# A change to a kernel

A Trainium2 kernel in raw Bass. Each change is traced through the code before it is run; then its result is given, and at the end why.

## The inputs

From the reference program:

~~~python
kernel_name = 'mk_cond_resid_d2_seqx_r8_a7a738'
~~~

The reference program's inputs, by name, type and shape:

~~~text
x: float32 [32, 128, 128]
condB_tauraws: float32 [32]
cond_256: float32 [32, 32]
condB_bn2: float32 [32]
cond_1024: float32 [32, 128]
itok_Sx32_0_1023: int32 [128, 32]
condB_uprev: float32 [32]
mask_SxS_bk0: bool [128, 128]
mask_Sx32_bk1: bool [128, 32]
L0_cond_tau_ctx: float32 []
L0_cond_Wg: float32 [128, 256]
L0_cond_bg: float32 [128]
L0_cond_Wn1: float32 [32, 128]
L0_cond_bn1: float32 [32]
L0_cond_Wsoma: float32 [128, 128]
L0_cond_bsoma: float32 [128]
L0_cond_Wtemp: float32 [128, 128]
L0_cond_btemp: float32 [128]
L0_cond_Wout: float32 [128, 128]
L0_cond_gamma: float32 [128]
L0_cond_beta: float32 [128]
L1_cond_Wq: float32 [128, 128]
L1_cond_bq: float32 [128]
L1_cond_Wk: float32 [128, 128]
L1_cond_bk: float32 [128]
L1_cond_Wv: float32 [128, 128]
L1_cond_bv: float32 [128]
L1_cond_Wo: float32 [128, 128]
L1_cond_bo: float32 [128]
~~~

## The kernel

This version passes the check below. Parts that the changes do not touch are left out, as marked.

~~~python
from contextlib import ExitStack
import numpy as np
import concourse.bass as bass
from concourse import mybir
F32 = mybir.dt.float32
BF16 = mybir.dt.bfloat16
I32 = mybir.dt.int32
U8 = mybir.dt.uint8
ALU = mybir.AluOpType
ACT = mybir.ActivationFunctionType
AX_X = mybir.AxisListType.X
P = 128
B = 32
GB = 4
G = B // GB
W = GB * P
D = 32
Q = 8
NCH = P // Q
NJ = NCH * D // P
H = 16
DH = P // H
K_SPARSE = 32
TERMS_Q = (0, 1, 0, 2, 1, 0)
TERMS_K = (0, 0, 1, 0, 1, 2)
NT = len(TERMS_Q)
KR = NT * DH
SLOT = 64
NU = H // 2
NZ = H // 4
BIG = 1.0e30
NT_RING = 8
SHIFTED_BY_POOL = (1, 2)
MOVED_BY_DVE = (1, 3)
SCALE = float(1.0 / np.sqrt(np.float32(DH)))
WCOLS = ["wg_x", "wg_ctx", "wsoma", "wtemp", "wout", "wq", "wk", "wv", "wo"]
COLS = ["bg", "bsoma", "btemp", "bq", "bk", "bmod", "bn1", "tau4"]
C_WN1 = len(COLS)
C_BLEND = C_WN1 + D
C_COLS = C_BLEND + D
R_TAU = 4 * P
R_U = R_TAU + D + 1
R_END = R_U + B
C_LT, C_LTM = 0, P
C_A = 2 * P
C_AM = C_A + NCH * D
C_P = C_AM + NCH * D
C_PM = C_P + D
C_T = C_PM + D
C_K = C_T + Q
C_END = C_K + P
VEC_STEPS = ["neg_abs_tau", "neg_relu_tau", "gate_biases", "mod_bias", "q_bias", "k_bias", "ones0", "ones1",
# ... lines 53 to 57 left out
ACT_STEPS = ["exp_tau", "softplus", "lt", "exp_blend", "decay_p", "apow", "decay_a", "exp_u", "w_a", "w_b3"]
def vec(name):
    return VEC_STEPS.index(name) + 1
def scal(name):
    return ACT_STEPS.index(name) + 1
def build(nc, x, w, wn2, cols, rows, consts, ident_in, idx, masks, out):
    with ExitStack() as ctx:
        def sb(name, shape, dt=F32):
            return ctx.enter_context(nc.sbuf_tensor(name, shape, dt))
        def sem(name):
            return ctx.enter_context(nc.semaphore(name))
        ident_sb = sb("ident_sb", [P, P])
        ident = ident_sb[:]
        w_sb = sb("w_sb", [P, len(WCOLS), P])
        wt = {n: w_sb[:, k, :] for k, n in enumerate(WCOLS)}
        wn2_sb = sb("wn2_sb", [D + 1, P])
        cols_sb = sb("cols_sb", [P, C_COLS])
# ... lines 75 to 101 left out
        x1b_all = sb("x1b_all", [P, B, P])
# ... lines 103 to 112 left out
        ARENA = 20 * W * 2 + 4 * W
        arena = sb("arena", [P, ARENA])
        at = [0]
        def take(n):
            at[0] += n
            assert at[0] <= ARENA, at[0]
            return arena[:, at[0] - n:at[0]]
# ... lines 120 to 152 left out
        oT = [take(W) for _ in range(2)]
        vx = [take(H * D).rearrange("p (h e) -> p h e", h=H) for _ in range(2)]
        nbias = [take(P) for _ in range(2)]
        dtmp = take(P)
        attn = [take(P) for _ in range(2)]
        attnT = [take(P) for _ in range(2)]
        yout = [take(W).rearrange("p (b c) -> p b c", b=GB) for _ in range(2)]
# ... lines 160 to 172 left out
        ps = [ctx.enter_context(nc.psum_tensor(f"ps{u}", [P, 4, W], F32)) for u in range(2)]
        def bank(u, k):
            return ps[u][:, k, :]
        names = (
            "small_loaded const_loaded x_loaded0 x_loaded1 w_loaded idx_loaded vec_step act_step blend_turned "
# ... lines 178 to 183 left out
            "a_done stack_loaded0 stack_loaded1 logits_begun score_ps negt_ready shifted prob_ready probT_ps "
            "probT_act probT_dve pv_ps oT_ready on_ps rden_ready attn_ready attnT_ps attnT_ready y_ps y_ready "
            "y_stored0 y_stored1 lncnt_ready neg_lc_ready v_copied bias_a bias_ready vx_zeroed ")
        s = {n: sem(n) for n in names.split()}
        block = ctx.enter_context(nc.Block())
        def at_start(i, m, before):
            return isinstance(i, int) and 2 * i + m < before
        def grp(i, m, k=1, c=0):
            return i * (2 * k) + (m * k + c)
        def group_cols(i, m):
            return bass.ds(i * (2 * W) + m * W, W)
        def group_rows(i, m):
            return bass.ds(i * (2 * GB) + m * GB, GB)
        def by_row(ap):
            return ap.rearrange("p (b c) -> p b c", b=GB)
        def each_row(ap):
            return ap.unsqueeze(1).broadcast_to([P, GB, P])
        def pipeline(eng, front, step, end):
            front(0, 0)
            step(0, 0)
            with eng.Fori(0, G // 2 - 1) as i:
                step(i, 1)
                step(i, 2)
            end()
        x_v = x.rearrange("b t c -> t b c")
        out_v = out.rearrange("b t c -> t b c")
        LAST = G // 2 - 1
        NB2 = 2 * GB
        EXPS = [1 if z in SHIFTED_BY_POOL else 4 for z in range(NZ)]
        def exps_of(i, c):
            return i * (sum(EXPS) * NB2) + (sum(EXPS) * (c // NZ) + sum(EXPS[:c % NZ]))
        def shifts_of(i, c):
            n = len(SHIFTED_BY_POOL)
            return i * (n * NB2) + (n * (c // NZ) + sum(z in SHIFTED_BY_POOL for z in range(c % NZ)))
        def probT_moved(eng, i, c):
            by_dve = c % NZ in MOVED_BY_DVE
            n = len(MOVED_BY_DVE) if by_dve else NZ - len(MOVED_BY_DVE)
            eng.wait_ge(s["probT_dve" if by_dve else "probT_act"],
                        i * (n * NB2) + (n * (c // NZ) + sum((z in MOVED_BY_DVE) == by_dve for z in range(c % NZ + 1))))
        @block.sync
        def _(sp):
            for dst, src, done in ((rows_sb[:], rows.broadcast_to([P, R_END]), "small_loaded"),
                                   (cols_sb[:], cols, "small_loaded"), (ident, ident_in, "small_loaded"),
                                   (by_row(xn[0]), x_v[:, 0:GB, :], "x_loaded0"), (c_sb, consts, "const_loaded"),
                                   (w_sb[:], w, "w_loaded"), (wn2_sb[:], wn2, "w_loaded"),
                                   (by_row(xn[1]), x_v[:, GB:2 * GB, :], "x_loaded1"),
                                   (idx_i[:], idx, "idx_loaded"), (masks_sb[:], masks, "idx_loaded")):
                sp.dma_start(dst, src).then_inc(s[done], 16)
            def load_x(i, m):
                sp.wait_ge(s["ctx_ps"], grp(i, m, 1, -1))
                sp.wait_ge(s["xb_ready"], grp(i, m, 1, -1))
                sp.dma_start(by_row(xn[m % 2]), x_v[:, group_rows(i, m), :]).then_inc(s[f"x_loaded{m % 2}"], 16)
            with sp.Fori(0, G // 2 - 1) as i:
                for m in (2, 3):
                    load_x(i, m)
            def load_stack(i, u):
                for which, (parts, terms) in enumerate(((q_parts, TERMS_Q), (k_parts, TERMS_K))):
                    for n, part in enumerate(terms):
                        for slot in range(2):
                            r0 = slot * SLOT + n * DH
                            dst = stack[u][which][r0:r0 + DH, :, :]
                            src = parts[slot * SLOT:(slot + 1) * SLOT, part, group_cols(i, u)]
                            sp.dma_start(dst, src).then_inc(s[f"stack_loaded{u}"], 16)
            def store(i, u):
                sp.wait_ge(s["y_ready"], i * NB2 + GB * (u + 1))
                sp.dma_start(out_v[:, group_rows(i, u), :], yout[u]).then_inc(s[f"y_stored{u}"], 16)
            sp.wait_ge(s["out_ps"], G - 1)
            load_stack(0, 0)
            sp.wait_ge(s["a_done"], 4)
            load_stack(0, 1)
            with sp.Fori(0, G // 2 - 1) as i:
                for u in range(2):
                    sp.wait_ge(s["score_ps"], i * (NZ * NB2) + NZ * GB * (u + 1))
                    load_stack(i + 1, u)
                    store(i, u)
            for u in range(2):
                store(G // 2 - 1, u)
            sp.wait_ge(s["y_stored0"], 16 * G // 2)
            sp.wait_ge(s["y_stored1"], 16 * G // 2)
        @block.tensor
        def _(pe):
            pe.wait_ge(s["small_loaded"], 48)
            pe.wait_ge(s["vec_step"], vec("blend_4"))
            pe.transpose(bank(1, 0)[:, 0:P], bl_4, ident).then_inc(s["blend_turned"], 1)
            def four(out_bank, lhs, rhs, done):
                for b in range(GB):
                    cs = slice(b * P, b * P + P)
                    mm = pe.matmul(out_bank[:, cs], lhs(cs), rhs(cs), start=True, stop=True)
                mm.then_inc(s[done], 1)
            def turned(out_bank, src, done):
                for b in range(GB):
                    cs = slice(b * P, b * P + P)
                    mm = pe.transpose(out_bank[:, cs], src[:, cs], ident)
                mm.then_inc(s[done], 1)
            def f_inputs(i, m):
                u = m % 2
                pe.wait_ge(s[f"x_loaded{u}"], i * 16 + 16 * (m // 2 + 1))
                if not at_start(i, m, 2):
                    pe.wait_ge(s["temporal_ready"], grp(i, m, 1, -1))
                turned(bank(u, 0), xn[u], "xT_ps")
                if at_start(i, m, 1):
                    pe.wait_ge(s["vec_step"], vec("lt"))
                four(bank(u, 1), lambda cs: xn[u][:, cs], lambda cs: lt[:], "ctx_ps")
            def f_dense(i, m):
                u = m % 2
                if at_start(i, m, 1):
                    pe.wait_ge(s["w_loaded"], 32)
                if not at_start(i, m, 2):
                    pe.wait_ge(s["ln_ready"], grp(i, m, GB, -GB))
                pe.wait_ge(s["xT_ready"], grp(i, m, 1, 1))
                pe.matmul(bank(u, 3)[0:D, :], wn1, xT[u], start=True, stop=True).then_inc(s["h1_ps"], 1)
                pe.matmul(bank(u, 0), wt["wsoma"], xT[u], start=True, stop=True).then_inc(s["soma_ps"], 1)
                pe.matmul(bank(u, 2), wt["wg_x"], xT[u], start=True, stop=False)
                pe.wait_ge(s["ctx_ready"], grp(i, m, 1, 1))
                pe.matmul(bank(u, 2), wt["wg_ctx"], ctxT[u], start=False, stop=True).then_inc(s["wg_ps"], 1)
            def f_modulation(i, m):
                u = m % 2
                pe.wait_ge(s["h1_ready"], grp(i, m, 1, 1))
                pe.matmul(bank(u, 1), wn2_sb[0:D, :], h1T[u][0:D, :], start=True, stop=True).then_inc(s["modT_ps"], 1)
                for b in range(GB):
                    mm = pe.matmul(bank(u, 3)[:, b * D:b * D + D], h1T[u][0:D + 1, b * P:b * P + P],
                                   wn2_sb[:, 0:D], start=True, stop=True)
                mm.then_inc(s["modn_ps"], 1)
            def f_gated(i, m):
                u = m % 2
                pe.wait_ge(s["gated_ready"], grp(i, m, 1, 1))
                turned(bank(u, 2), gT[u], "gn_ps")
# ... lines 311 to 325 left out
            def b_states(i, m):
                u = m % 2
                pe.wait_ge(s["gn_ready"], grp(i, m, 1, 1))
                for j in range(NJ):
# ... lines 330 to 336 left out
                    for b in range(GB):
# ... lines 338 to 340 left out
                        mm = pe.matmul(bank(u, 2 + j % 2)[:, cs], mod_a[u][:, b * W + j * P:b * W + j * P + P],
                                       gn[u][:, cs], start=True, stop=True)
                    mm.then_inc(s["state_ps"], 1)
            def b_cross(i, m):
                u = m % 2
                pe.wait_ge(s["prod_ready"], grp(i, m, Q, Q))
                pe.wait_ge(s["bh_ready"], grp(i, m, NJ, NJ))
                for j in range(NJ):
                    mm = pe.matmul(bank(u, 0)[32 * j:32 * j + 32, :], decay_p[:], bh[u][:, j, :],
                                   start=True, stop=True)
                mm.then_inc(s["cross_ps"], 1)
            def b_crossT(i, m):
                u = m % 2
                pe.wait_ge(s["cross_ready"], grp(i, m, 1, 1))
                turned(bank(u, 1), crn[u], "crossT_ps")
            def b_gate(i, m):
                u = m % 2
                pe.wait_ge(s["temporal_ready"], grp(i, m, 1, 1))
                pe.matmul(bank(u, 2), wt["wtemp"], temporalT[u], start=True, stop=True).then_inc(s["temp_ps"], 1)
            def b_out(i, m):
                u = m % 2
                if at_start(i, m, 1):
                    pe.wait_ge(s["vec_step"], vec("w_out"))
                pe.wait_ge(s["mixed_ready"], grp(i, m, 1, 1))
                four(bank(u, 3), lambda cs: sg[u][:, cs], lambda cs: wt["wout"], "out_ps")
            def c_x1T(i, m):
                u = m % 2
                pe.wait_ge(s["x1_ready"], grp(i, m, 1, 1))
                pe.wait_ge(s["modn_tanh"], (G if isinstance(i, int) and 2 * i + m > G - 3 else grp(i, m, 1, 3)))
                pe.wait_ge(s["ln_ready"], grp(i, m, GB, GB))
                turned(bank(u, 3), x1g[u], "x1T_ps")
            def c_qk(i, m):
                u = m % 2
                pe.wait_ge(s["gn_ready"], (G if isinstance(i, int) and 2 * i + m > G - 3 else grp(i, m, 1, 3)))
                pe.wait_ge(s["temp_tanh"], grp(i, m, 1, 1))
                pe.wait_ge(s["x1T_ready"], grp(i, m, 1, 1))
                pe.matmul(bank(u, 2), wt["wq"], x1T, start=True, stop=True).then_inc(s["q_ps"], 1)
                pe.matmul(bank(u, 3), wt["wk"], x1T, start=True, stop=True).then_inc(s["k_ps"], 1)
            def c_v(i, m):
                u = m % 2
                pe.wait_ge(s["qk_f_ready"], grp(i, m, 2, 1))
                four(bank(u, 2), lambda cs: x1T[:, cs], lambda cs: wt["wv"], "v_ps")
            def front(i, m):
                f_inputs(i, m)
                f_dense(i, m)
                f_modulation(i, m)
                f_gated(i, m)
                f_lags(i, m, range(Q))
            def step(i, m):
                f_inputs(i, m + 1)
                b_states(i, m)
                f_dense(i, m + 1)
                b_cross(i, m)
                f_modulation(i, m + 1)
                b_crossT(i, m)
                f_gated(i, m + 1)
                if not at_start(i, m, 1):
                    c_x1T(i, m - 1)
                f_lags(i, m + 1, range(0, 4))
                b_gate(i, m)
                if not at_start(i, m, 1):
                    c_qk(i, m - 1)
                f_lags(i, m + 1, range(4, 6))
                b_out(i, m)
                if not at_start(i, m, 1):
                    c_v(i, m - 1)
                f_lags(i, m + 1, range(6, Q))
            def end():
                b_states(LAST, 1)
                c_x1T(LAST, 0)
# ... lines 411 to 418 left out
                c_v(LAST, 1)
            pipeline(pe, front, step, end)
            pe.wait_ge(s["v_stored"], G)
            pe.sem_inc(s["a_done"], 1)
            pe.wait_ge(s["a_done"], 4)
            def scores(i, n, z):
                u, b = n // GB % 2, n % GB
                if z == 0 and b == 0:
                    pe.wait_ge(s[f"stack_loaded{u}"], i * (16 * 4 * NT) + 16 * 4 * NT * (1 + n // NB2))
                c = NZ * n + z
                if isinstance(i, int) and NZ * NB2 * i + c < 2:
                    pass
                else:
                    pe.wait_ge(s["negt_ready"], i * (4 * NZ * NB2) + 4 * (c - 1))
                for k in range(4):
                    r0, tile = SLOT * (z % 2), 4 * (z // 2) + k
                    mm = pe.matmul(ps[0][:, c % 2, k * P:k * P + P],
                                   stack[u][0][r0:r0 + KR, tile, b * P:b * P + P],
                                   stack[u][1][r0:r0 + KR, tile, b * P:b * P + P], start=True, stop=True)
                mm.then_inc(s["score_ps"], 1)
            def turn(i, n, z):
                c = NZ * n + z
                pe.wait_ge(s["prob_ready"], exps_of(i, c + 1))
                if not (isinstance(i, int) and NZ * NB2 * i + c < 2):
                    probT_moved(pe, i, c - 2)
                for k in range(4):
                    mm = pe.transpose(ps[0][:, 2 + c % 2, k * P:k * P + P], prob[c % 4][:, k * P:k * P + P], ident)
                mm.then_inc(s["probT_ps"], 1)
            def values(i, n, z):
                c = NZ * n + z
                probT_moved(pe, i, c)
                if z == 0:
                    pe.wait_ge(s["v_copied"], i * NB2 + (n + 1))
                    if not (isinstance(i, int) and NB2 * i + n < 1):
                        pe.wait_ge(s["oT_ready"], i * NB2 + n)
                for k in range(4):
                    mm = pe.matmul(ps[1][32 * k:32 * k + 32, 0, z * P:z * P + P], vx[n % 2][:, 4 * z + k, :],
                                   probT[c % 2][:, k * P:k * P + P], start=True, stop=True)
                mm.then_inc(s["pv_ps"], 1)
            def turn_o(i, n):
                pe.wait_ge(s["oT_ready"], i * NB2 + (n + 1))
                if not (isinstance(i, int) and NB2 * i + n < 1):
                    pe.wait_ge(s["attn_ready"], i * NB2 + n)
                for z in range(NZ):
                    mm = pe.transpose(ps[1][:, 1, z * P:z * P + P], oT[n % 2][:, z * P:z * P + P], ident)
                mm.then_inc(s["on_ps"], 1)
            def turn_attn(i, n):
                pe.wait_ge(s["attn_ready"], i * NB2 + (n + 1))
                if not (isinstance(i, int) and NB2 * i + n < 1):
                    pe.wait_ge(s["attnT_ready"], i * NB2 + n)
                pe.transpose(ps[1][:, 2, 0:P], attn[n % 2], ident).then_inc(s["attnT_ps"], 1)
            def project(i, n):
                pe.wait_ge(s["attnT_ready"], i * NB2 + (n + 1))
                if not (isinstance(i, int) and NB2 * i + n < 1):
                    pe.wait_ge(s["y_ready"], i * NB2 + n)
                pe.matmul(ps[1][:, 3, 0:P], attnT[n % 2], wt["wo"], start=True, stop=True).then_inc(s["y_ps"], 1)
            def step(i, n, last=False, first=False):
                for z in range(NZ):
                    if not last:
                        scores(i, n + 1, z)
                    turn(i, n, z)
                    if not first and z == 0:
                        turn_o(i, n - 1)
                    if not first and z == 2:
                        turn_attn(i, n - 1)
                    if z >= 1:
                        values(i, n, z - 1)
                    if not first and z == 3:
                        project(i, n - 1)
                values(i, n, NZ - 1)
            for z in range(NZ):
                scores(0, 0, z)
            for n in range(2):
                step(0, n, first=(n == 0))
            with pe.Fori(0, B // NB2 - 1) as i:
                for n in range(2, 2 + NB2):
                    step(i, n)
            for n in range(2, NB2):
                step(B // NB2 - 1, n, last=(n == NB2 - 1))
            turn_o(B // NB2 - 1, NB2 - 1)
            turn_attn(B // NB2 - 1, NB2 - 1)
            project(B // NB2 - 1, NB2 - 1)
        @block.scalar
        def _(act):
            act.wait_ge(s["small_loaded"], 48)
            act.wait_ge(s["vec_step"], vec("neg_abs_tau"))
            act.activation(sp_b, sp_a, ACT.Exp).then_inc(s["act_step"], 1)
            act.wait_ge(s["act_step"], scal("exp_tau"))
            act.activation(sp_c, sp_b, ACT.Ln, bias=1.0).then_inc(s["act_step"], 1)
            act.wait_ge(s["const_loaded"], 16)
            act.wait_ge(s["vec_step"], vec("log_decay"))
            act.activation(exp_lt, c_sb[:, C_LT:C_LT + P], ACT.Exp, scale=lna[:, D + 1:D + 2])\
                .then_inc(s["act_step"], 1)
            act.wait_ge(s["vec_step"], vec("blend_negmax"))
# ... lines 513 to 518 left out
            def f_inputs(i, m):
                u = m % 2
                act.wait_ge(s["xT_ps"], grp(i, m, 1, 1))
                act.activation(xT[u], bank(u, 0), ACT.Copy).then_inc(s["xT_ready"], 1)
                act.wait_ge(s["ctx_ps"], grp(i, m, 1, 1))
                act.activation(ctxT[u], bank(u, 1), ACT.Copy).then_inc(s["ctx_ready"], 1)
            def f_dense(i, m):
                u = m % 2
# ... lines 527 to 535 left out
            def f_modulation(i, m):
                u = m % 2
                act.wait_ge(s["modT_ps"], grp(i, m, 1, 1))
                act.activation(thd[u], bank(u, 1), ACT.Tanh, bias=hb[:, 2:3], scale=0.5).then_inc(s["modT_tanh"], 1)
                act.wait_ge(s["modn_ps"], grp(i, m, 1, 1))
                act.activation(thn[u], bank(u, 3)[:, 0:P], ACT.Tanh, scale=0.5).then_inc(s["modn_tanh"], 1)
                act.wait_ge(s["modT_ready"], grp(i, m, 1, 1))
                act.activation(mod_pa[u][:], modT[u], ACT.Copy).then_inc(s["mod_part1"], 1)
            def f_gated(i, m):
                u = m % 2
                act.wait_ge(s["gn_ps"], grp(i, m, 1, 1))
                act.activation(gn[u], bank(u, 2), ACT.Copy).then_inc(s["gn_ready"], 1)
                act.activation(mod_pb[u][64:96, :], modT[u][64:96, :], ACT.Copy).then_inc(s["mod_part1b"], 1)
            def b_cross(i, m):
                u = m % 2
                act.wait_ge(s["cross_ps"], grp(i, m, 1, 1))
                act.activation(crn[u], bank(u, 0), ACT.Copy).then_inc(s["cross_ready"], 1)
            def b_gate(i, m):
                u = m % 2
                act.wait_ge(s["temp_ps"], grp(i, m, 1, 1))
                act.activation(tg[u], bank(u, 2), ACT.Tanh, bias=hb[:, 1:2], scale=0.5).then_inc(s["temp_tanh"], 1)
            def c_x1T(i, m):
                u = m % 2
                act.wait_ge(s["x1T_ps"], grp(i, m, 1, 1))
                if not at_start(i, m, 1):
                    act.wait_ge(s["v_ps"], grp(i, m, 1, 0))
                act.activation(x1T, bank(u, 3), ACT.Copy).then_inc(s["x1T_ready"], 1)
            def c_qk(i, m):
                u = m % 2
# ... lines 565 to 571 left out
                for n, parts in enumerate((q_parts, k_parts)):
                    act.wait_ge(s["qk_f_ready"], grp(i, m, 2, n + 1))
                    act.activation(parts[:, 0, group_cols(i, m)], qk_f[n], ACT.Copy).then_inc(s["part1_ready"], 1)
            def front(i, m):
                f_inputs(i, m)
                f_dense(i, m)
                act.wait_ge(s["vec_step"], vec("w_lag"))
                act.activation(lag_a[:], w_lag, ACT.Copy).then_inc(s["act_step"], 1)
                act.activation(lag_b[96:128], w_lag[96:128], ACT.Copy).then_inc(s["act_step"], 1)
                f_modulation(i, m)
                f_gated(i, m)
            def step(i, m):
                f_inputs(i, m + 1)
                f_dense(i, m + 1)
                b_cross(i, m)
                f_modulation(i, m + 1)
                f_gated(i, m + 1)
                if not at_start(i, m, 1):
                    c_x1T(i, m - 1)
                b_gate(i, m)
                if not at_start(i, m, 1):
                    c_qk(i, m - 1)
            def end():
                c_x1T(LAST, 0)
                b_cross(LAST, 1)
                c_qk(LAST, 0)
                b_gate(LAST, 1)
                c_x1T(LAST, 1)
                c_qk(LAST, 1)
            pipeline(act, front, step, end)
            act.wait_ge(s["vec_step"], vec("cnt_one"))
            act.activation(lncnt[:], cnt1[:], ACT.Ln).then_inc(s["lncnt_ready"], 1)
            act.wait_ge(s["part1_ready"], 2 * G)
            act.sem_inc(s["a_done"], 1)
            act.wait_ge(s["a_done"], 4)
            def exps(i, n, z):
                c = NZ * n + z
                if not (isinstance(i, int) and NZ * NB2 * i + c < 4):
                    act.wait_ge(s["probT_ps"], i * (NZ * NB2) + (c - 3))
                if z in SHIFTED_BY_POOL:
                    act.wait_ge(s["shifted"], shifts_of(i, c + 1))
                    act.activation(prob[c % 4], neg_t[c % NT_RING], ACT.Exp, scale=-1.0).then_inc(s["prob_ready"], 1)
                    return
                for k in range(4):
                    act.wait_ge(s["negt_ready"], i * (4 * NZ * NB2) + (4 * c + k + 1))
                    act.activation(prob[c % 4][:, k * P:k * P + P], neg_t[c % NT_RING][:, k * P:k * P + P], ACT.Exp,
                                   bias=neg_max[:, n % 2, 4 * z + k:4 * z + k + 1], scale=-1.0)\
                        .then_inc(s["prob_ready"], 1)
            def move(i, n, z):
                c = NZ * n + z
                act.wait_ge(s["probT_ps"], i * (NZ * NB2) + (c + 1))
                if not (isinstance(i, int) and NZ * NB2 * i + c < 2):
                    act.wait_ge(s["pv_ps"], i * (NZ * NB2) + (c - 1))
                act.activation(probT[c % 2], ps[0][:, 2 + c % 2, :], ACT.Copy).then_inc(s["probT_act"], 1)
            def move_o(i, n):
                act.wait_ge(s["pv_ps"], i * (NZ * NB2) + NZ * (n + 1))
                act.activation(oT[n % 2], ps[1][:, 0, :], ACT.Copy).then_inc(s["oT_ready"], 1)
            def move_attn(i, n):
                act.wait_ge(s["attnT_ps"], i * NB2 + (n + 1))
                act.activation(attnT[n % 2], ps[1][:, 2, 0:P], ACT.Copy).then_inc(s["attnT_ready"], 1)
            def step(i, n, last=False, first=False):
                for z in range(NZ):
                    if z not in MOVED_BY_DVE:
                        move(i, n, z)
                    if not first and z == 2:
                        move_attn(i, n - 1)
                    if not last:
                        exps(i, n + 1, z)
                move_o(i, n)
            for z in range(NZ):
                exps(0, 0, z)
            for n in range(2):
                step(0, n, first=(n == 0))
            with act.Fori(0, B // NB2 - 1) as i:
                for n in range(2, 2 + NB2):
                    step(i, n)
            for n in range(2, NB2):
                step(B // NB2 - 1, n, last=(n == NB2 - 1))
            move_attn(B // NB2 - 1, NB2 - 1)
        @block.vector
        def _(dve):
            count = [0]
            def pro(name, ins):
                count[0] += 1
                assert VEC_STEPS[count[0] - 1] == name, name
                ins.then_inc(s["vec_step"], 1)
                dve.wait_ge(s["vec_step"], count[0])
            for n in range(2):
                dve.memset(mod_pb[n][0:64, :], 0.0).then_inc(s["half_set"], 1)
            dve.memset(lag_b[0:64], 0.0).then_inc(s["half_set"], 1)
            dve.wait_ge(s["small_loaded"], 48)
            dve.tensor_copy(tau34[:, 0:D], rows_sb[:, R_TAU:R_TAU + D]).then_inc(s["half_set"], 1)
            dve.tensor_copy(tau34[:, D:D + 1], col["tau4"]).then_inc(s["half_set"], 1)
# ... lines 665 to 715 left out
                pro("use", dve.tensor_scalar(use_b[:], lam, 1.0, None, ALU.is_ge))
# ... lines 717 to 725 left out
            def chunks(ap, a, b):
                return ap.rearrange("p (n q) -> p n q", q=Q)[:, :, a:b]
            def packed(ap, lag):
                return ap[:, 0:(W // Q) * (Q - lag)].rearrange("p (n q) -> p n q", q=Q - lag)
            def f_gated(i, m):
                u = m % 2
                dve.wait_ge(s["xT_ready"], grp(i, m, 1, 1))
                dve.wait_ge(s["gate_tanh"], grp(i, m, 1, 1))
                dve.scalar_tensor_tensor(gT[u], th[u], 1.0, xT[u], ALU.add, ALU.mult).then_inc(s["gated_ready"], 1)
# ... lines 735 to 760 left out
            def b_states(i, m):
                u = m % 2
                for j in range(NJ):
                    dve.wait_ge(s["state_ps"], grp(i, m, NJ, j + 1))
                    dve.tensor_tensor(by_row(bh[u][:, j, :]), by_row(bank(u, 2 + j % 2)), each_row(half_bw[:]),
                                      ALU.mult).then_inc(s["bh_ready"], 1)
            def b_temporal(i, m):
                u = m % 2
                dve.wait_ge(s["lag_added"], grp(i, m, Q - 1, Q - 1))
                dve.wait_ge(s["crossT_ps"], grp(i, m, 1, 1))
                dve.tensor_tensor(temporalT[u], bank(u, 1), acc[u], ALU.add).then_inc(s["temporal_ready"], 1)
            def b_mixed(i, m):
                u = m % 2
                dve.wait_ge(s["temp_tanh"], grp(i, m, 1, 1))
                dve.scalar_tensor_tensor(sg[u], tg[u], 1.0, somaT[u], ALU.add, ALU.mult)\
                    .then_inc(s["mixed_ready"], 1)
# ... lines 777 to 788 left out
            def b_norm(i, m):
                u = m % 2
                dve.wait_ge(s["rstd_ready"], grp(i, m, 1, 1))
                for b in range(GB):
                    cs = slice(b * P, b * P + P)
                    dve.tensor_scalar(ln[u][:, cs], bank(u, 3)[:, cs], moments[:, u, b, 0:1], rstd[:, u, b:b + 1],
                                      ALU.subtract, ALU.mult).then_inc(s["ln_ready"], 1)
# ... lines 796 to 807 left out
            def c_values(i, m):
                u = m % 2
                dve.wait_ge(s["v_ps"], grp(i, m, 1, 1))
                dve.tensor_tensor(v_all[:, group_rows(i, m), :], by_row(bank(u, 2)), each_row(bv), ALU.add)\
                    .then_inc(s["v_stored"], 1)
            def front(i, m):
                f_gated(i, m)
                f_modulation(i, m)
                f_lags(i, m, range(Q))
                late_tables()
            def step(i, m):
                b_states(i, m)
                f_gated(i, m + 1)
                f_modulation(i, m + 1)
                b_temporal(i, m)
                f_lags(i, m + 1, range(0, 4))
                b_mixed(i, m)
                f_lags(i, m + 1, range(4, 6))
                if not at_start(i, m, 1):
                    c_values(i, m - 1)
                f_lags(i, m + 1, range(6, Q))
                b_moments(i, m)
                if not at_start(i, m, 1):
                    c_split(i, m - 1)
                b_norm(i, m)
            def end():
                b_states(LAST, 1)
                b_temporal(LAST, 1)
                c_values(LAST, 0)
                b_mixed(LAST, 1)
                b_moments(LAST, 1)
                c_split(LAST, 0)
                b_norm(LAST, 1)
                c_values(LAST, 1)
                c_split(LAST, 1)
            pipeline(dve, front, step, end)
            dve.wait_ge(s["lncnt_ready"], 1)
            dve.tensor_tensor(neg_lc[:], cnt[1][:], lncnt[:], ALU.subtract).then_inc(s["neg_lc_ready"], 1)
# ... lines 846 to 848 left out
            def logits(i, n, z):
                c = NZ * n + z
                if z == 0:
                    dve.wait_ge(s["bias_ready"], i * NB2 + (n + 1))
                if not (isinstance(i, int) and NZ * NB2 * i + c < NT_RING):
                    dve.wait_ge(s["prob_ready"], exps_of(i, c - NT_RING + 1))
                dve.wait_ge(s["score_ps"], i * (NZ * NB2) + (c + 1))
                dve.sem_inc(s["logits_begun"], 1)
                for k in range(4):
                    cs = slice(k * P, k * P + P)
                    h = 4 * z + k
                    dve.tensor_tensor_reduce(out=neg_t[c % NT_RING][:, cs], in0=ps[0][:, c % 2, cs], in1=nbias[n % 2],
                                             scale=1.0, scalar=3.0e38, op0=ALU.add, op1=ALU.min,
                                             accum_out=neg_max[:, n % 2, h:h + 1]).then_inc(s["negt_ready"], 1)
            def move(i, n, z):
                c = NZ * n + z
                if not (isinstance(i, int) and NZ * NB2 * i + c < 2):
                    dve.wait_ge(s["pv_ps"], i * (NZ * NB2) + (c - 1))
                dve.wait_ge(s["probT_ps"], i * (NZ * NB2) + (c + 1))
                dve.tensor_copy(probT[c % 2], ps[0][:, 2 + c % 2, :]).then_inc(s["probT_dve"], 1)
            def normalise(i, n):
                dve.wait_ge(s["on_ps"], i * NB2 + (n + 1))
                o = ps[1][:, 1, :].rearrange("p (h e) -> p h e", e=D)
                dve.reciprocal(rden[:, n % 2, :], o[:, :, DH]).then_inc(s["rden_ready"], 1)
                dve.wait_ge(s["rden_ready"], i * NB2 + (n + 1))
                dve.tensor_tensor(attn[n % 2].rearrange("p (h e) -> p h e", e=DH), o[:, :, 0:DH],
                                  rden[:, n % 2, :].unsqueeze(2).broadcast_to([P, H, DH]), ALU.mult)\
                    .then_inc(s["attn_ready"], 1)
            def result(i, n):
                dve.wait_ge(s["y_ps"], i * NB2 + (n + 1))
                u, b = n // GB % 2, n % GB
                if b == 0 and not (isinstance(i, int) and NB2 * i + n < NB2):
                    dve.wait_ge(s[f"y_stored{u}"], i * 16 + 16 * (n // NB2))
                dve.tensor_tensor(yout[u][:, b, :], ps[1][:, 3, 0:P], x1b_all[:, i * NB2 + n, :]
                                  if isinstance(i, int) else x1b_all[:, bass.ds(i * NB2 + n, 1), :]
                                  .rearrange("p a c -> p (a c)"), ALU.add).then_inc(s["y_ready"], 1)
            def step(i, n, last=False):
                for z in range(NZ):
                    if not last:
                        logits(i, n + 1, z)
                    if z in MOVED_BY_DVE:
                        move(i, n, z)
                    if z == 0 and not (isinstance(i, int) and NB2 * i + n < 2):
                        result(i, n - 2)
                    if z == 1 and not (isinstance(i, int) and NB2 * i + n < 1):
                        normalise(i, n - 1)
            for z in range(NZ):
                logits(0, 0, z)
            for n in range(2):
                step(0, n)
            with dve.Fori(0, B // NB2 - 1) as i:
                for n in range(2, 2 + NB2):
                    step(i, n)
            for n in range(2, NB2):
                step(B // NB2 - 1, n, last=(n == NB2 - 1))
            result(B // NB2 - 1, NB2 - 2)
            normalise(B // NB2 - 1, NB2 - 1)
            result(B // NB2 - 1, NB2 - 1)
        @block.gpsimd
        def _(pool):
            pool.memset(minus_half[:], -0.5).then_inc(s["x1b_ready"], 1)
            pool.wait_ge(s["x1b_ready"], 1)
            pool.wait_ge(s["small_loaded"], 48)
            def f_inputs(i, m):
                u = m % 2
                if not at_start(i, m, 2):
                    pool.wait_ge(s["x1_ready"], grp(i, m, 1, -1))
                pool.wait_ge(s[f"x_loaded{u}"], i * 16 + 16 * (m // 2 + 1))
                pool.tensor_tensor(by_row(xb[u]), by_row(xn[u]), each_row(beta), ALU.add).then_inc(s["xb_ready"], 1)
            def f_decayed(i, m, rows_):
# ... lines 919 to 935 left out
            def b_rstd(i, m):
                u = m % 2
                pool.wait_ge(s["vareps_ready"], grp(i, m, 1, 1))
                pool.tensor_tensor(rstd[:, u, :], vareps[:, u, :], minus_half[:], ALU.pow).then_inc(s["rstd_ready"], 1)
            def c_residual(i, m):
                u = m % 2
                pool.wait_ge(s["ln_ready"], grp(i, m, GB, GB))
                pool.tensor_tensor(by_row(ln[u]), by_row(ln[u]), each_row(gamma), ALU.mult)\
                    .then_inc(s["scaled_ready"], 1)
                pool.wait_ge(s["scaled_ready"], grp(i, m, 1, 1))
                pool.wait_ge(s["xb_ready"], grp(i, m, 1, 1))
                pool.tensor_tensor(x1g[u], ln[u], xb[u], ALU.add).then_inc(s["x1_ready"], 1)
            def c_keep(i, m):
                u = m % 2
                pool.wait_ge(s["x1_ready"], grp(i, m, 1, 1))
                pool.tensor_tensor(x1b_all[:, group_rows(i, m), :], by_row(x1g[u]), each_row(bo), ALU.add)\
                    .then_inc(s["x1b_ready"], 1)
            def front(i, m):
                f_inputs(i, m)
                f_decayed(i, m, range(0, 2))
                f_lags(i, m)
                f_decayed(i, m, range(2, GB))
            def step(i, m):
                if not at_start(i, m, 1):
                    c_residual(i, m - 1)
                f_inputs(i, m + 1)
                f_decayed(i, m + 1, range(0, 2))
                f_lags(i, m + 1)
                b_rstd(i, m)
                f_decayed(i, m + 1, range(2, GB))
                if not at_start(i, m, 1):
                    c_keep(i, m - 1)
            def end():
                c_residual(LAST, 0)
                b_rstd(LAST, 1)
                c_keep(LAST, 0)
                c_residual(LAST, 1)
                c_keep(LAST, 1)
            pipeline(pool, front, step, end)
            pool.wait_ge(s["x1b_ready"], G + 1)
            pool.sem_inc(s["a_done"], 1)
            pool.wait_ge(s["a_done"], 4)
            for n in range(2):
                pool.memset(vx[n], 0.0).then_inc(s["vx_zeroed"], 1)
            for n in range(2):
                pool.wait_ge(s["vx_zeroed"], n + 1)
                pool.memset(vx[n][:, :, DH:DH + 1], 1.0).then_inc(s["vx_zeroed"], 1)
            pool.wait_ge(s["vx_zeroed"], 4)
            def row_of(ap, i, n):
                return ap[:, i * NB2 + n:i * NB2 + n + 1] if isinstance(i, int) else ap[:, bass.ds(i * NB2 + n, 1)]
            def prepare_bias(i, n):
                first = isinstance(i, int) and NB2 * i + n < 2
                if not first:
                    pool.wait_ge(s["negt_ready"], i * (4 * NZ * NB2) + 4 * NZ * (n - 1))
                if isinstance(i, int) and NB2 * i + n == 0:
                    pool.wait_ge(s["neg_lc_ready"], 1)
                else:
                    pool.wait_ge(s["bias_ready"], i * NB2 + n)
                pool.tensor_tensor(nbias[n % 2], neg_lc[:], row_of(use_b, i, n).broadcast_to([P, P]), ALU.mult)\
                    .then_inc(s["bias_a"], 1)
                pool.tensor_tensor(dtmp, not_prior[:], row_of(dense_lam, i, n).broadcast_to([P, P]), ALU.mult)\
                    .then_inc(s["bias_a"], 1)
                pool.wait_ge(s["bias_a"], i * (2 * NB2) + 2 * (n + 1))
                pool.tensor_tensor(nbias[n % 2], nbias[n % 2], dtmp, ALU.add).then_inc(s["bias_ready"], 1)
            def prepare_values(i, n):
                if not (isinstance(i, int) and NB2 * i + n < 2):
                    pool.wait_ge(s["pv_ps"], i * (NZ * NB2) + NZ * (n - 1))
                v = v_all[:, i * NB2 + n, :] if isinstance(i, int) else \
                    v_all[:, bass.ds(i * NB2 + n, 1), :].rearrange("p a c -> p (a c)")
                pool.tensor_copy(vx[n % 2][:, :, 0:DH], v.rearrange("p (h e) -> p h e", e=DH))\
                    .then_inc(s["v_copied"], 1)
            def shift(i, n, z):
                c = NZ * n + z
                pool.wait_ge(s["negt_ready"], i * (4 * NZ * NB2) + 4 * (c + 1))
                t4 = neg_t[c % NT_RING].rearrange("p (h k) -> p h k", h=4)
                pool.tensor_tensor(t4, t4, neg_max[:, n % 2, 4 * z:4 * z + 4].unsqueeze(2).broadcast_to([P, 4, P]),
                                   ALU.subtract).then_inc(s["shifted"], 1)
            def step(i, n):
                end = isinstance(i, int) and NB2 * i + n
                for z in SHIFTED_BY_POOL:
                    if end < B - 1:
                        shift(i, n + 1, z)
                    if z == SHIFTED_BY_POOL[0] and end < B - 2:
                        prepare_bias(i, n + 2)
                if end < B - 2:
                    prepare_values(i, n + 2)
            for n in range(2):
                prepare_bias(0, n)
                prepare_values(0, n)
            for z in SHIFTED_BY_POOL:
                shift(0, 0, z)
            for n in range(2):
                step(0, n)
            with pool.Fori(0, B // NB2 - 1) as i:
                for n in range(2, 2 + NB2):
                    step(i, n)
            for n in range(2, NB2):
                step(B // NB2 - 1, n)
_ORDER = ["x", "w", "wn2", "cols", "rows", "consts", "ident", "idx", "masks"]
def shape_constants():
    c = np.zeros((P, C_END), np.float32)
    r = np.arange(P)
    lag = r[None, :] - r[:, None]
    c[:, C_LT:C_LT + P] = np.maximum(lag, 0)
    c[:, C_LTM:C_LTM + P] = lag >= 0
    to_start = np.repeat(np.arange(NCH) * Q, D)[None, :] - r[:, None]
    c[:, C_A:C_A + NCH * D] = np.maximum(to_start, 0)
    c[:, C_AM:C_AM + NCH * D] = to_start > 0
    inside = np.arange(D)[None, :] - (r // D * Q)[:, None]
    c[:, C_P:C_P + D] = np.clip(inside, 0, Q)
    c[:, C_PM:C_PM + D] = (inside >= 0) & (inside < Q)
    c[:, C_T:C_T + Q] = np.arange(Q)[None, :]
    c[:, C_K:C_K + P] = r[None, :]
    return c
def kernel(x, condB_tauraws, cond_256, condB_bn2, cond_1024, itok_Sx32_0_1023, condB_uprev, mask_SxS_bk0,
           mask_Sx32_bk1, L0_cond_tau_ctx, L0_cond_Wg, L0_cond_bg, L0_cond_Wn1, L0_cond_bn1, L0_cond_Wsoma,
           L0_cond_bsoma, L0_cond_Wtemp, L0_cond_btemp, L0_cond_Wout, L0_cond_gamma, L0_cond_beta, L1_cond_Wq,
           L1_cond_bq, L1_cond_Wk, L1_cond_bk, L1_cond_Wv, L1_cond_bv, L1_cond_Wo, L1_cond_bo):
    import concourse.bacc as bacc
    from concourse.bass_utils import run_bass_kernel_spmd
    def arr(a):
        return np.asarray(a)
    order = np.arange(P).reshape(NZ // 2, 2, 4, DH).transpose(1, 3, 0, 2).reshape(P)
    wg = arr(L0_cond_Wg).T
# ... lines 1060 to 1063 left out
    bn2 = np.tile(arr(condB_bn2), four)
    columns = {"bg": L0_cond_bg, "bsoma": L0_cond_bsoma, "btemp": L0_cond_btemp, "bq": arr(L1_cond_bq)[order],
               "bk": arr(L1_cond_bk)[order], "bmod": bn2, "bn1": np.tile(arr(L0_cond_bn1), four),
               "tau4": np.tile(taus, four)}
    arrays = {
        "x": arr(x),
        "w": np.stack(weights, axis=1),
        "wn2": np.concatenate([np.tile(arr(cond_256).T, (1, four)), bn2[None, :]]),
# ... lines 1072 to 1082 left out
    for name in _ORDER:
        a = np.ascontiguousarray(arrays[name])
        ins[f"in_{name}"] = a
        args.append(nc.dram_tensor(f"in_{name}", a.shape, mybir.dt.from_np(a.dtype), kind="ExternalInput").ap())
    out = nc.dram_tensor("out", (B, P, P), F32, kind="ExternalOutput").ap()
# ... lines 1088 to 1090 left out
~~~

## The check

Each version is built for the chip and then run in the instruction-level simulator with its race detector on. The run must end, and the outputs must be finite and agree with the reference within bounds. A version can fail by a data race, a semaphore race, a deadlock, NaN or inf, wrong values, a read of memory that it has not written, or a refusal by the build. The simulator fills memory that was never written with NaN and refuses most reads of bytes that still belong to an earlier tile.

## Change 1, to the kernel above

~~~diff
--- before.py
+++ after.py
@@ -30,8 +30,8 @@
 NZ = H // 4
 BIG = 1.0e30
 NT_RING = 8
-SHIFTED_BY_POOL = (1, 2)
-MOVED_BY_DVE = (1, 3)
+SHIFTED_BY_POOL = (0, 1, 3)
+MOVED_BY_DVE = (1,)
 SCALE = float(1.0 / np.sqrt(np.float32(DH)))
 WCOLS = ["wg_x", "wg_ctx", "wsoma", "wtemp", "wout", "wq", "wk", "wv", "wo"]
 COLS = ["bg", "bsoma", "btemp", "bq", "bk", "bmod", "bn1", "tau4"]
@@ -209,6 +209,17 @@
         out_v = out.rearrange("b t c -> t b c")
         LAST = G // 2 - 1
         NB2 = 2 * GB
+        PEELED = 4
+        def row_no(i, n):
+            return NB2 * i + n if isinstance(i, int) else PEELED
+        def over_rows(eng, step):
+            for n in range(PEELED):
+                step(0, n)
+            with eng.Fori(0, B // NB2 - 1) as i:
+                for n in range(PEELED, PEELED + NB2):
+                    step(i, n)
+            for n in range(PEELED, NB2):
+                step(B // NB2 - 1, n)
         EXPS = [1 if z in SHIFTED_BY_POOL else 4 for z in range(NZ)]
         def exps_of(i, c):
             return i * (sum(EXPS) * NB2) + (sum(EXPS) * (c // NZ) + sum(EXPS[:c % NZ]))
@@ -449,10 +460,10 @@
                 probT_moved(pe, i, c)
                 if z == 0:
                     pe.wait_ge(s["v_copied"], i * NB2 + (n + 1))
-                    if not (isinstance(i, int) and NB2 * i + n < 1):
-                        pe.wait_ge(s["oT_ready"], i * NB2 + n)
+                    if row_no(i, n) >= 2:
+                        pe.wait_ge(s["oT_ready"], i * NB2 + (n - 1))
                 for k in range(4):
-                    mm = pe.matmul(ps[1][32 * k:32 * k + 32, 0, z * P:z * P + P], vx[n % 2][:, 4 * z + k, :],
+                    mm = pe.matmul(ps[1][32 * k:32 * k + 32, n % 2, z * P:z * P + P], vx[n % 2][:, 4 * z + k, :],
                                    probT[c % 2][:, k * P:k * P + P], start=True, stop=True)
                 mm.then_inc(s["pv_ps"], 1)
             def turn_o(i, n):
@@ -460,41 +471,38 @@
                 if not (isinstance(i, int) and NB2 * i + n < 1):
                     pe.wait_ge(s["attn_ready"], i * NB2 + n)
                 for z in range(NZ):
-                    mm = pe.transpose(ps[1][:, 1, z * P:z * P + P], oT[n % 2][:, z * P:z * P + P], ident)
+                    mm = pe.transpose(ps[1][:, 2, z * P:z * P + P], oT[n % 2][:, z * P:z * P + P], ident)
                 mm.then_inc(s["on_ps"], 1)
             def turn_attn(i, n):
                 pe.wait_ge(s["attn_ready"], i * NB2 + (n + 1))
-                if not (isinstance(i, int) and NB2 * i + n < 1):
+                if row_no(i, n) >= 1:
                     pe.wait_ge(s["attnT_ready"], i * NB2 + n)
-                pe.transpose(ps[1][:, 2, 0:P], attn[n % 2], ident).then_inc(s["attnT_ps"], 1)
+                    pe.wait_ge(s["y_ready"], i * NB2 + n)
+                pe.transpose(ps[1][:, 3, 0:P], attn[n % 2], ident).then_inc(s["attnT_ps"], 1)
             def project(i, n):
                 pe.wait_ge(s["attnT_ready"], i * NB2 + (n + 1))
-                if not (isinstance(i, int) and NB2 * i + n < 1):
-                    pe.wait_ge(s["y_ready"], i * NB2 + n)
-                pe.matmul(ps[1][:, 3, 0:P], attnT[n % 2], wt["wo"], start=True, stop=True).then_inc(s["y_ps"], 1)
-            def step(i, n, last=False, first=False):
+                pe.matmul(ps[1][:, 3, P:2 * P], attnT[n % 2], wt["wo"], start=True, stop=True).then_inc(s["y_ps"], 1)
+            def step(i, n):
                 for z in range(NZ):
-                    if not last:
-                        scores(i, n + 1, z)
                     turn(i, n, z)
-                    if not first and z == 0:
-                        turn_o(i, n - 1)
-                    if not first and z == 2:
-                        turn_attn(i, n - 1)
+                    row, quad = n + 1 + (z + 1) // NZ, (z + 1) % NZ
+                    if row_no(i, row) < B:
+                        scores(i, row, quad)
                     if z >= 1:
                         values(i, n, z - 1)
-                    if not first and z == 3:
-                        project(i, n - 1)
-                values(i, n, NZ - 1)
-            for z in range(NZ):
-                scores(0, 0, z)
-            for n in range(2):
-                step(0, n, first=(n == 0))
-            with pe.Fori(0, B // NB2 - 1) as i:
-                for n in range(2, 2 + NB2):
-                    step(i, n)
-            for n in range(2, NB2):
-                step(B // NB2 - 1, n, last=(n == NB2 - 1))
+                    elif row_no(i, n) >= 1:
+                        values(i, n - 1, NZ - 1)
+                    if z == 1 and row_no(i, n) >= 1:
+                        turn_o(i, n - 1)
+                    if z == 1 and row_no(i, n) >= 2:
+                        project(i, n - 2)
+                    if z == 3 and row_no(i, n) >= 1:
+                        turn_attn(i, n - 1)
+            for c in range(NZ + 1):
+                scores(0, c // NZ, c % NZ)
+            over_rows(pe, step)
+            values(B // NB2 - 1, NB2 - 1, NZ - 1)
+            project(B // NB2 - 1, NB2 - 2)
             turn_o(B // NB2 - 1, NB2 - 1)
             turn_attn(B // NB2 - 1, NB2 - 1)
             project(B // NB2 - 1, NB2 - 1)
@@ -625,28 +633,26 @@
                 act.activation(probT[c % 2], ps[0][:, 2 + c % 2, :], ACT.Copy).then_inc(s["probT_act"], 1)
             def move_o(i, n):
                 act.wait_ge(s["pv_ps"], i * (NZ * NB2) + NZ * (n + 1))
-                act.activation(oT[n % 2], ps[1][:, 0, :], ACT.Copy).then_inc(s["oT_ready"], 1)
+                act.activation(oT[n % 2], ps[1][:, n % 2, :], ACT.Copy).then_inc(s["oT_ready"], 1)
             def move_attn(i, n):
                 act.wait_ge(s["attnT_ps"], i * NB2 + (n + 1))
-                act.activation(attnT[n % 2], ps[1][:, 2, 0:P], ACT.Copy).then_inc(s["attnT_ready"], 1)
-            def step(i, n, last=False, first=False):
+                act.activation(attnT[n % 2], ps[1][:, 3, 0:P], ACT.Copy).then_inc(s["attnT_ready"], 1)
+            def step(i, n):
                 for z in range(NZ):
                     if z not in MOVED_BY_DVE:
                         move(i, n, z)
-                    if not first and z == 2:
-                        move_attn(i, n - 1)
-                    if not last:
-                        exps(i, n + 1, z)
-                move_o(i, n)
-            for z in range(NZ):
+                    if z == 0 and row_no(i, n) >= 1:
+                        move_o(i, n - 1)
+                    if z == 0 and row_no(i, n) >= 2:
+                        move_attn(i, n - 2)
+                    row, quad = n + (z + 3) // NZ, (z + 3) % NZ
+                    if row_no(i, row) < B:
+                        exps(i, row, quad)
+            for z in range(3):
                 exps(0, 0, z)
-            for n in range(2):
-                step(0, n, first=(n == 0))
-            with act.Fori(0, B // NB2 - 1) as i:
-                for n in range(2, 2 + NB2):
-                    step(i, n)
-            for n in range(2, NB2):
-                step(B // NB2 - 1, n, last=(n == NB2 - 1))
+            over_rows(act, step)
+            move_o(B // NB2 - 1, NB2 - 1)
+            move_attn(B // NB2 - 1, NB2 - 2)
             move_attn(B // NB2 - 1, NB2 - 1)
         @block.vector
         def _(dve):
@@ -868,7 +874,7 @@
                 dve.tensor_copy(probT[c % 2], ps[0][:, 2 + c % 2, :]).then_inc(s["probT_dve"], 1)
             def normalise(i, n):
                 dve.wait_ge(s["on_ps"], i * NB2 + (n + 1))
-                o = ps[1][:, 1, :].rearrange("p (h e) -> p h e", e=D)
+                o = ps[1][:, 2, :].rearrange("p (h e) -> p h e", e=D)
                 dve.reciprocal(rden[:, n % 2, :], o[:, :, DH]).then_inc(s["rden_ready"], 1)
                 dve.wait_ge(s["rden_ready"], i * NB2 + (n + 1))
                 dve.tensor_tensor(attn[n % 2].rearrange("p (h e) -> p h e", e=DH), o[:, :, 0:DH],
@@ -879,28 +885,22 @@
                 u, b = n // GB % 2, n % GB
                 if b == 0 and not (isinstance(i, int) and NB2 * i + n < NB2):
                     dve.wait_ge(s[f"y_stored{u}"], i * 16 + 16 * (n // NB2))
-                dve.tensor_tensor(yout[u][:, b, :], ps[1][:, 3, 0:P], x1b_all[:, i * NB2 + n, :]
+                dve.tensor_tensor(yout[u][:, b, :], ps[1][:, 3, P:2 * P], x1b_all[:, i * NB2 + n, :]
                                   if isinstance(i, int) else x1b_all[:, bass.ds(i * NB2 + n, 1), :]
                                   .rearrange("p a c -> p (a c)"), ALU.add).then_inc(s["y_ready"], 1)
-            def step(i, n, last=False):
+            def step(i, n):
                 for z in range(NZ):
-                    if not last:
+                    if row_no(i, n + 1) < B:
                         logits(i, n + 1, z)
                     if z in MOVED_BY_DVE:
                         move(i, n, z)
-                    if z == 0 and not (isinstance(i, int) and NB2 * i + n < 2):
+                    if z == 2 and row_no(i, n) >= 2:
                         result(i, n - 2)
-                    if z == 1 and not (isinstance(i, int) and NB2 * i + n < 1):
+                    if z == 2 and row_no(i, n) >= 1:
                         normalise(i, n - 1)
             for z in range(NZ):
                 logits(0, 0, z)
-            for n in range(2):
-                step(0, n)
-            with dve.Fori(0, B // NB2 - 1) as i:
-                for n in range(2, 2 + NB2):
-                    step(i, n)
-            for n in range(2, NB2):
-                step(B // NB2 - 1, n, last=(n == NB2 - 1))
+            over_rows(dve, step)
             result(B // NB2 - 1, NB2 - 2)
             normalise(B // NB2 - 1, NB2 - 1)
             result(B // NB2 - 1, NB2 - 1)
@@ -1011,26 +1011,19 @@
                 pool.tensor_tensor(t4, t4, neg_max[:, n % 2, 4 * z:4 * z + 4].unsqueeze(2).broadcast_to([P, 4, P]),
                                    ALU.subtract).then_inc(s["shifted"], 1)
             def step(i, n):
-                end = isinstance(i, int) and NB2 * i + n
                 for z in SHIFTED_BY_POOL:
-                    if end < B - 1:
+                    if row_no(i, n + 1) < B:
                         shift(i, n + 1, z)
-                    if z == SHIFTED_BY_POOL[0] and end < B - 2:
+                    if z == SHIFTED_BY_POOL[0] and row_no(i, n + 2) < B:
                         prepare_bias(i, n + 2)
-                if end < B - 2:
+                if row_no(i, n + 2) < B:
                     prepare_values(i, n + 2)
             for n in range(2):
                 prepare_bias(0, n)
                 prepare_values(0, n)
             for z in SHIFTED_BY_POOL:
                 shift(0, 0, z)
-            for n in range(2):
-                step(0, n)
-            with pool.Fori(0, B // NB2 - 1) as i:
-                for n in range(2, 2 + NB2):
-                    step(i, n)
-            for n in range(2, NB2):
-                step(B // NB2 - 1, n)
+            over_rows(pool, step)
 _ORDER = ["x", "w", "wn2", "cols", "rows", "consts", "ident", "idx", "masks"]
 def shape_constants():
     c = np.zeros((P, C_END), np.float32)
~~~

### Trace

1. Hunks in order.
- Constants: `SHIFTED_BY_POOL = (0, 1, 3)` and `MOVED_BY_DVE = (1,)`. These touch the counts of `prob_ready`, `shifted`, `probT_act` and `probT_dve`.
- Helpers: `row_no` and `over_rows`, peeling 4 rows.
- PE: `values` writes `ps[1]` bank n%2, `turn_o` moves to bank 2, `turn_attn` to bank 3 columns 0:128, and `project` to bank 3 columns 128:256. Scores run 5 quads ahead.
- ACT: matching banks, `exps` 3 quads ahead, `move_o(n-1)` and `move_attn(n-2)` at z=0.
- DVE: `normalise` reads bank 2, `result` reads bank 3 columns 128:256, both at z=2.
- Pool: the same order with new guards and `over_rows`.

2. Row coverage. B=32 and NB2=8. The head runs rows 0..3. The loop runs i=0,1,2 with n=4..11, giving rows 4..11, 12..19 and 20..27. The tail runs i=3 with n=4..7, giving rows 28..31. With a register i, `row_no` returns 4, so every `>= 1`, `>= 2` and `< B` guard is true. The largest row named in the loop is 2*8+13 = 29, inside 32. In the tail, rows 32 and 33 are dropped by the guard. Coverage is exact.

3. Quad order. PE prefix scores are c=0..4, and step c issues `scores` for c+5: (0,0) gives c=5, (0,3) gives row 2 quad 0 = c=8. The ACT prefix is c=0..2, and step c issues c+3. `values` at step c is c-1, closed by the tail `values(..., NZ - 1)`. Thus `score_ps`, `prob_ready` and `pv_ps` keep counting quads consecutively.

4. Changed counts. EXPS becomes [1,1,4,1], sum 7. `exps_of(i,c)` gives 56i + 7(c//4) + prefix, and ACT emits exactly those increments. For `shifted`, Pool emits z=0,1,3 per row, and `shifts_of(i,c+1)` gives 1, 2 and 3 for c=0,1,3. DVE moves one quad per row: for c=5, `probT_dve` must reach 2. ACT moves z=0,2,3: for c=7, `probT_act` must reach 6. All match.

5. Score banks. Can `scores(c)` overwrite `ps[0]` bank c%2 while DVE reads it? It waits `negt_ready` ≥ 4(c-1), meaning quads through c-2 are done, whose bank is the same. For c=4 this is 12, reachable during the prefix logits. Turn banks 2 and 3 wait through `probT_moved(pe, i, c - 2)`, the same parity's last reader.

6. Stacks. A new group is waited at quad 0 with b==0. In the loop the calls reach n=8 (step 6, z=3) and n=12 (step 10, z=3). Both ask for 16·4·NT·(i+2), the second fill on `stack_loaded0` and `stack_loaded1` when i=0. Row 12 of trip i is row 4 of trip i+1, so the loop's omitted quad 0 of row 4 was already issued. SP reloads after `score_ps` 16 or 32, which count c=0..15 and 0..31. Row 12's scores at step 10 need SP past `store(0,0)`, which needs `y_ready` 4, given by DVE step 5. Row 16's scores at step 14 need `y_ready` 8, given at step 9.

7. Value banks. `values(n,0)` waits `oT_ready` ≥ n-1, so `move_o(n-2)`, the last reader of bank n%2, has finished. Row 2 waits 1; row 4 in the loop waits 3 when i=0. `move_o(n)` waits `pv_ps` 4(n+1). While ACT reads bank n%2, PE can fill only the other. oT[n%2] was read by `turn_o(n-2)`, issued at PE step n-1 before values(n,3) at step n+1. The Trainium skill's TensorE page states that matmuls start and complete in program order, so `pv_ps` covers that read.

8. Bank 2. `turn_o(n)` waits `attn_ready` ≥ n, the end of `normalise(n-1)`, and `normalise(n)` waits `on_ps` n+1. attn[n%2] was read by `turn_attn(n-2)` at PE step n-1, before `turn_o(n)` at step n+1, so `on_ps` orders the reuse.

9. Bank 3 now has three users: PE, ACT and DVE. The Trainium skill's PSUM page says even disjoint columns of one bank and quadrant collide across engines. Can ACT or DVE be reading when PE writes?
- `turn_attn(n)` waits `attnT_ready` n and `y_ready` n, so the prior ACT and DVE reads have ended.
- `project(n)` waits `attnT_ready` n+1, so ACT has finished row n. DVE's reading of y(n-1) ended before `turn_attn(n)` on the same PE queue.
- ACT's read of attnT(n) follows `attnT_ps` n+1, hence `y_ready` n. DVE's read of y(n) follows `project(n)`, after ACT's read.
The removed `y_ready` wait in `project` is replaced by the one in `turn_attn`. Order on PE is project(n-2) at step n z=1, turn_attn(n-1) at step n z=3, project(n-1) at step n+1 z=1. In the tail, project(30) precedes turn_attn(31). Each matmul is start and stop, so clearing the bank's written bits loses no partial sum. attnT[n%2] is overwritten after `turn_attn(n)`, behind project(n-2).

10. prob and probT. `exps(c)` waits `probT_ps` c-3, meaning turn(c-4) has read prob[c%4]. Moves wait `pv_ps` c-1, meaning values(c-2) has read probT[c%2].

11. neg_t and neg_max. Quad 0 and 3 are new on Pool, quad 2 now goes directly to ACT. Could logits(c) overwrite neg_max under a Pool read? Logits wait for exps(c-8), same quad and parity, and that exp waits for its shift. For z=2 ACT reads neg_max with `negt_ready` per head. Both forms compute exp(neg_max - neg_t).

12. Cycle check around step n, n≥2.
- PE z=0: turn needs exps(n,0), issued by ACT at step n-1 z=1. scores(n+1,1) needs logits(n,3) from DVE step n-1. values(n-1,3) needs ACT's last move.
- ACT z=0: move(n,0), then move_o(n-1) on values(n-1,3), then move_attn(n-2) on PE step n-1 z=3, then exps(n,3), whose shift needs logits(n,3).
- PE z=1: turn(n,1); scores(n+1,2) on logits(n+1,0); values(n,0); turn_o(n-1) and project(n-2) on those ACT moves.
- DVE z=1 move needs turn(n,1) and values(n-1,3). DVE z=2: logits(n+1,2), then result(n-2) and normalise(n-1), fed by PE z=1.
- PE z=2: scores(n+1,3) on logits(n+1,1); values(n,1) on the DVE move. PE z=3: scores(n+2,0) on logits(n+1,2), ahead of result; turn_attn(n-1) on DVE z=2.
No backward edge appears.

13. Pool. prepare_bias(n+2) now follows shift(n+1,0) and needs only logits through row n. prepare_values(n+2) at the end of step n needs values(n,3), at PE step n+1 z=0, itself needing exps(n+1,0), whose shift came earlier in Pool step n. The next shift(n+2,0) is wanted by ACT step n+1 z=1. The chain advances.

14. Tail and output. ACT ends move_o(31), move_attn(30), move_attn(31); PE ends values, project(30), turn_o(31), turn_attn(31), project(31); DVE ends result(30), normalise(31), result(31). turn_attn(31) wants `y_ready` 31, from result(30). For yout, loop calls now use rows 2..9: argument 4 waits `y_stored1` 16i, argument 8 waits `y_stored0` 16(i+1), both the preceding store of that buffer.

15. Phase boundary: rows 0 and 1 start without waits for an earlier reader in banks 0 and 1, and row 0 in banks 2 and 3, behind `a_done` ≥ 4. PE, ACT and Pool increments are printed; the fourth increment falls in an omitted DVE stretch that the diff leaves alone. PSUM operands stay fp32, inside one bank, and no Pool operand is in PSUM.

16. Weighing: no fault was found. The riskiest new access is the shared bank 3, closed by `pe.wait_ge(s["y_ready"], i * NB2 + n)` in `turn_attn` together with the `attnT_ready` wait in `project`. The remaining risk is a missed cycle in the deeper schedule. The forecast is a pass.

Verdict before the run: it passes the check (chance of passing: 88 in 100).

### Result

The version passed the check.

## Why change 1 passed

A near version failed with a data race:

~~~text
PsumBankConflict: PSUM bank conflict (core 0): DVE READ(ps1) and the earlier PE WRITE(ps1) both use PSUM bank 7, partitions 0-31, and nothing orders them: the earlier instruction is PE instruction #780 and engine DVE is only synchronized with PE instructions through #763.
Prior Instruction I-1101 :  PE Matmult wait:S[attnT_ready]>=1 out=[dt.float32@ps1_set+1536:[[2048, 128], [1, 128]]] in=[dt.float32@ident_sb_set:[[128, 128], [1, 128]], dt.float32@arena_set+17920:[[22528, 128], [1, 128]]] start_tensor_calc=True stop_tensor_calc=True is_transpose=True tile_size=(128, 128) tile_position=(0, 0)  update:S[attnT_ps]++1
[cut]
~~~

From that version to this one:

~~~diff
--- before.py
+++ after.py
@@ -476,11 +476,10 @@
             def turn_attn(i, n):
                 pe.wait_ge(s["attn_ready"], i * NB2 + (n + 1))
-                if not (isinstance(i, int) and NB2 * i + n < 1):
+                if row_no(i, n) >= 1:
                     pe.wait_ge(s["attnT_ready"], i * NB2 + n)
+                    pe.wait_ge(s["y_ready"], i * NB2 + n)
                 pe.transpose(ps[1][:, 3, 0:P], attn[n % 2], ident).then_inc(s["attnT_ps"], 1)
             def project(i, n):
                 pe.wait_ge(s["attnT_ready"], i * NB2 + (n + 1))
-                if not (isinstance(i, int) and NB2 * i + n < 1):
-                    pe.wait_ge(s["y_ready"], i * NB2 + n)
                 pe.matmul(ps[1][:, 3, P:2 * P], attnT[n % 2], wt["wo"], start=True, stop=True).then_inc(s["y_ps"], 1)
             def step(i, n):
@@ -896,8 +895,8 @@
                     if z in MOVED_BY_DVE:
                         move(i, n, z)
+                    if z == 2 and row_no(i, n) >= 2:
+                        result(i, n - 2)
                     if z == 2 and row_no(i, n) >= 1:
                         normalise(i, n - 1)
-                    if z == 3 and row_no(i, n) >= 2:
-                        result(i, n - 2)
             for z in range(NZ):
                 logits(0, 0, z)
~~~

It holds because every handover of `ps[1]` bank 3 is ordered. That bank holds the `turn_attn` result in columns 0:P and the `project` result in P:2*P. ACT reads the first and DVE the second.

The easiest break is `turn_attn(n)` writing while DVE's `result(n-1)` still reads. `pe.wait_ge(s["y_ready"], i * NB2 + n)` before the transpose prevents it. In the other direction, `project(n)` waits `attnT_ready` n+1, so ACT has finished before PE writes again.

The near version had that `y_ready` wait only in `project`, and DVE issued `normalise(n - 1)` at z == 2 before `result(n - 2)` at z == 3. At row 2, `normalise(1)` could release `turn_attn(1)` with `result(0)` still to come. The message shows this: a PE transpose to offset 1536 (3·512, so bank 3 of `ps1`, bank 7 overall) carrying `attnT_ready>=1`, which fits `turn_attn(1)`. The DVE read is likely `result(0)`, since the message is cut.

The rule is in the message and in the Trainium skill's PSUM page: two engines in one bank and quadrant need ordering, even at disjoint columns.

The move of `result` places it ahead of `normalise`. By the printed code the new wait alone would order the pair; that variant is not run.

On a chip. No chip run of this version is shown, and a pass in the simulator leaves that open.

The trace in hindsight. The forecast was right. Step 9 decided it: it names the three users of bank 3 and closes them with `y_ready` n and `attnT_ready` n+1. Recounted, `turn_attn(1)` waits `y_ready` 1, which is `result(0)`, and `turn_attn(31)` waits 31, which is `result(30)`. The counts in steps 2, 4, 6 and 14 recompute: rows 0 to 31, 56 per trip, `probT_dve` 2, `probT_act` 6, and `y_ready` 4 and 8 at DVE steps 5 and 9. Step 15 rests on left-out lines for the fourth `a_done` increment. The pass settles, for the simulator, the doubts about a cycle in the deeper schedule and about that increment.

To carry over. When results read by different engines are packed into one PSUM bank, check that each PE write waits for the last reader of every column range there, and recheck it when a wait moves from one writer to the other.
